# A change to a kernel

A Trainium2 kernel in raw Bass. Each change is traced through the code before it is run; then its result is given, and at the end why.

## The inputs

The reference program's inputs, by name, type and shape:

~~~text
x: float32 [16, 256, 256]
ctx_1024: float32 [16, 256, 256]
mask_BxS2_bk0: bool [16, 256]
mask_1x1xSxS2_ik0: int32 [1, 1, 256, 256]
g_xattn: float32 [4]
g_ffn: float32 [4]
L0_xattn_ln_x_g: float32 [256]
L0_xattn_ln_x_b: float32 [256]
L0_xattn_ln_l_g: float32 [256]
L0_xattn_ln_l_b: float32 [256]
L0_xattn_Wq: float32 [256, 1024]
L0_xattn_Wkv: float32 [256, 2048]
L0_xattn_Wout: float32 [1024, 256]
L0_xattn_ln_o_g: float32 [256]
L0_xattn_ln_o_b: float32 [256]
L0_ffn_Wq: float32 [256, 256]
L0_ffn_bq: float32 [256]
L0_ffn_Wk: float32 [256, 256]
L0_ffn_bk: float32 [256]
L0_ffn_Wv: float32 [256, 256]
L0_ffn_bv: float32 [256]
L0_ffn_Wp: float32 [256, 256]
L0_ffn_bp: float32 [256]
L0_ffn_Wr: float32 [15, 256]
L0_ffn_br: float32 [15]
L0_ffn_Ws: float32 [2, 256]
L0_ffn_bs: float32 [2]
L0_ffn_temperature: float32 [16, 1, 1]
L0_ffn_query_embedding: float32 [16, 1, 16]
L1_xattn_W_out: float32 [256, 256]
L1_xattn_b_out: float32 [256]
L1_ffn_gate_w: float32 [256, 32]
L1_ffn_shared_gate_w: float32 [256, 512]
L1_ffn_shared_up_w: float32 [256, 512]
L1_ffn_shared_down_w: float32 [512, 256]
L1_ffn_routed_gate_w: float32 [32, 256, 512]
L1_ffn_routed_up_w: float32 [32, 256, 512]
L1_ffn_routed_down_w: float32 [32, 512, 256]
L2_xattn_w_sim: float32 [768]
L2_xattn_b_sim: float32 [1]
L2_xattn_W_qv: float32 [1024, 256]
L2_xattn_b_qv: float32 [256]
L2_ffn_Win: float32 [256, 64]
L2_ffn_bin_: float32 [64]
L2_ffn_W1: float32 [64, 16]
L2_ffn_b1: float32 [64, 16]
L2_ffn_W2: float32 [64, 16]
L2_ffn_b2: float32 [64]
L2_ffn_Wout: float32 [64, 256]
L2_ffn_bout: float32 [256]
L3_xattn_w_out: float32 [256, 256]
L3_xattn_b_out: float32 [256]
L3_ffn_router_w: float32 [32, 256]
L3_ffn_router_bias: float32 [32]
L3_ffn_gate_w: float32 [32, 128, 256]
L3_ffn_up_w: float32 [32, 128, 256]
L3_ffn_down_w: float32 [32, 256, 128]
L3_ffn_sgate_w: float32 [512, 256]
L3_ffn_sup_w: float32 [512, 256]
L3_ffn_sdown_w: float32 [256, 512]
~~~

## The kernel

This version passes the check below. Parts that the changes do not touch are left out, as marked.

~~~python
from contextlib import ExitStack
import concourse.bass as bass
from concourse import mybir
P = 128
F32 = mybir.dt.float32
BF16 = mybir.dt.bfloat16
I32 = mybir.dt.int32
U32 = mybir.dt.uint32
U8 = mybir.dt.uint8
ALU = mybir.AluOpType
ACT = mybir.ActivationFunctionType
AX = mybir.AxisListType
# ... lines 13 to 16 left out
HD = 16
# ... lines 18 to 20 left out
class Rotation:
# ... lines 22 to 31 left out
    def count(self, name):
        return self.n[name] // self.slots + 1
    def wait_room(self, pe, name):
        if self.count(name) > 1:
            pe.wait_ge(self.taken(name), self.count(name) - 1)
    def wait_full(self, eng, name):
        eng.wait_ge(self.full(name), self.count(name))
    def wait_taken(self, eng, name):
        eng.wait_ge(self.taken(name), self.count(name))
# ... lines 41 to 58 left out
def build(nc, a, out, B, stages):
    T = 2 * B
    D = 256
    C = D // P
    top = ExitStack()
    with top:
# ... lines 65 to 120 left out
        def roots(pool, widths, asked, given, before=0):
# ... lines 122 to 157 left out
        def narrow_pe(pe, rg, ac, tag, w, queries_ready, values_ready):
# ... lines 159 to 169 left out
            def by_query(g):
                for i in (2 * g, 2 * g + 1):
                    rg.wait_room(pe, (tag, "S", i))
                for t in range(2):
                    for r in range(4):
# ... lines 175 to 178 left out
                        if t == 1 and r % 2 == 1:
                            ins.then_inc(rg.full((tag, "S", 2 * g + r // 2)), 1)
            def by_key(g):
                for i in (2 * g, 2 * g + 1):
                    rg.wait_room(pe, (tag, "T", i))
                masked = "neg_mask_t" in w
                if masked:
                    for r in range(4):
                        s, n = bank("T", g, r)
                        for k in range(2):
                            pe.matmul(ring[:, s, n + 256 * k:n + 256 * k + 256], w["ident_bf"][:], w["neg_mask_t"][:, k, :],
                                      start=(k == 0), stop=False, skip_group_check=True)
                for k in range(2):
                    for r in range(4):
                        s, n = bank("T", g, r)
                        ins = pe.matmul(ring[:, s, n + 256 * k:n + 256 * k + 256],
                                        k_t[SLOT * r:SLOT * r + SLOT, g, k * P:(k + 1) * P], q_t[SLOT * r:SLOT * r + SLOT, g, :],
                                        start=not masked, stop=True, skip_group_check=True)
                        if k == 1 and r % 2 == 1:
                            ins.then_inc(rg.full((tag, "T", 2 * g + r // 2)), 1)
# ... lines 199 to 215 left out
            rg.wait_taken(pe, (tag, "Q", 0))
            by_query(0)
            by_query(1)
            rg.wait_taken(pe, (tag, "Q", 1))
            by_query(2)
            for i in range(4):
                rg.wait_taken(pe, (tag, "S", i))
# ... lines 223 to 226 left out
            for i in range(4, 8):
                rg.wait_taken(pe, (tag, "S", i))
            queries((tag, "Q2", 1), range(2, 4))
            values_ready()
            by_key(1)
            values(0)
            rg.wait_taken(pe, (tag, "Q2", 1))
            by_key(2)
            values(1)
            by_key(3)
# ... lines 237 to 246 left out
        def narrow_act(act, rg, ac, tag, w, scale):
# ... lines 248 to 252 left out
            def weights(i):
# ... lines 254 to 259 left out
                act.activation(probs[:, i % 4, :, :, :].rearrange("p j k n -> p (j k n)"), ring[:, rg.slot(name), :],
                               ACT.Exp, scale=scale).then_inc(rg.taken(name), 1)
# ... lines 262 to 266 left out
            queries((tag, "Q", 0), 0)
            queries((tag, "Q", 1), 2)
            rg.wait_full(act, (tag, "S", 3))
            queries((tag, "Q2", 0), 0)
            rg.wait_full(act, (tag, "S", 7))
# ... lines 272 to 280 left out
        def narrow_maxima(dve, rg, tag, w):
            for i in range(8):
                name = (tag, "S", i)
# ... lines 284 to 289 left out
                if i >= 2:
                    rg.wait_taken(dve, (tag, "S", i - 2))
# ... lines 292 to 329 left out
        def on(b):
            return 0 <= b < B
        if "A" in stages:
            with ExitStack() as ph:
# ... lines 334 to 353 left out
                k_norm, l_norm, o_norm, f_norm, c_norm = norms
# ... lines 355 to 446 left out
                w_order = []
                for i in range(-1, B + 2):
# ... lines 449 to 468 stand in the diff
                    for k in ("f", "c"):
                        n_order += [("cT", b)] * (k == "c")
                        n_order += [(k, "Q", b)] + [(k, "S", b, i) for i in range(8)] + [(k, "Q2", b)] + [(k, "T", b, i) for i in range(8)] + [(k, "O", b)]
                    v_order += [("fxT", b), ("fq", b), ("fv", b), ("f", "av", b, 0), ("f", "av", b, 1), ("f", "HT", b), ("gate", b), ("fp", b)]
                    v_order += [("c", "av", b, 0), ("c", "av", b, 1), ("c", "HT", b), ("cp", b)]
                with Stage() as ctx:
                    wr = Rotation(w_order, 3, [sem(ctx, f"a_w_full{i}") for i in range(3)], [sem(ctx, f"a_w_taken{i}") for i in range(3)])
# ... lines 476 to 508 left out
                    def _(pool):
                        def root(k, norm, count):
                            pool.wait_ge(asked[k], count)
                            pool.tensor_tensor(norm[3][:], norm[2][:], minus_half[:, 0:2], ALU.pow).then_inc(given[k], 1)
                        def scale(w, u, t):
                            pool.wait_ge(inverted, 2 * (PAIRS * w + u) + t + 1)
                            for h in (2 * u, 2 * u + 1):
                                ins = pool.tensor_scalar(wide_p[:, h % 4, t, :], wide_p[:, h % 4, t, :], w_inv[:, t, h:h + 1], 1.0, ALU.mult, ALU.mult)
                            ins.then_inc(weights_scaled, 1)
                        for i in range(-1, B + 2):
                            f = i - 1
                            for u in range(PAIRS):
                                if on(i):
# ... lines 522 to 540 stand in the diff
                        def features(name, w, tile):
                            if name[0] == "lT":
# ... lines 543 to 545 left out
                            wr.wait_room(pe, name)
                            for c in range(C):
# ... lines 548 to 554 stand in the diff
                            name = ("K", w, u)
                            wr.wait_room(pe, name)
# ... lines 557 to 562 stand in the diff
                                ins = pe.matmul(wbank(name)[:, 0:256], wq[:, c, u * P:(u + 1) * P], kv_t[w % 2][:, c, 256:512],
                                                start=(c == 0), stop=(c == C - 1))
                            ins.then_inc(wr.full(name), 1)
                        def scores(w, u, t):
                            if t == 0:
                                wr.wait_taken(pe, ("K", w, u))
                                wr.wait_taken(pe, ("Q", w, u))
                            for j in range(2):
                                wr.wait_room(pe, ("S", w, u, t, j))
                            for j in range(2):
                                name = ("S", w, u, t, j)
# ... lines 574 to 583 left out
                        def weights_by_key(w, u, t):
                            pe.wait_ge(weights_scaled, 2 * (PAIRS * w + u) + t + 1)
                            for h in range(2):
                                name = ("PT", w, u, t, h)
                                wr.wait_room(pe, name)
                                for k in range(4):
                                    ins = pe.transpose(wbank(name)[:, P * k:P * k + P], wide_p[:, (2 * u + h) % 4, t, k * P:(k + 1) * P], ident[:])
                                ins.then_inc(wr.full(name), 1)
                        def pair_values(w, u):
                            name = ("AV", w, u)
                            wr.wait_taken(pe, ("V", w, u))
                            for t in range(2):
                                for h in range(2):
                                    wr.wait_taken(pe, ("PT", w, u, t, h))
# ... lines 598 to 603 left out
                        def wide_out(w, t):
                            name = ("wo", w)
                            if t == 0:
                                for u in range(PAIRS):
                                    wr.wait_taken(pe, ("AV", w, u))
                                wr.wait_room(pe, name)
                            for j in range(PAIRS):
                                ins = pe.matmul(wbank(name)[:, 256 * t:256 * t + 256], wide_t[:, j, t * P:(t + 1) * P], wout[:, j, :],
                                                start=(j == 0), stop=(j == PAIRS - 1), skip_group_check=True)
                            if t == 1:
                                ins.then_inc(wr.full(name), 1)
# ... lines 615 to 667 left out
                        def queries(k, b):
                            pe.wait_ge(queries_ready[k], b + 1)
                            turn_queries((k, "Q", b))
                        def queries_again(k, b):
                            for i in range(8):
                                nr.wait_taken(pe, (k, "S", b, i))
                            turn_queries((k, "Q2", b))
                        def by_query(k, b, g):
                            if g == 0:
                                nr.wait_taken(pe, ("fk", b) if k == "f" else ("cT", b))
                                nr.wait_taken(pe, (k, "Q", b))
                            for i in (2 * g, 2 * g + 1):
                                nr.wait_room(pe, (k, "S", b, i))
                            for t in range(2):
                                for r in range(4):
                                    name = (k, "S", b, 2 * g + r // 2)
# ... lines 684 to 688 left out
                        def by_key(k, b, g):
                            if g == 0:
                                nr.wait_taken(pe, (k, "Q2", b))
                            for i in (2 * g, 2 * g + 1):
                                nr.wait_room(pe, (k, "T", b, i))
                            for m in range(2):
                                for r in range(4):
                                    name = (k, "T", b, 2 * g + r // 2)
                                    n = 512 * (r % 2) + 256 * m
                                    ins = pe.matmul(nslot(name)[:, n:n + 256], k_t[SLOT * r:SLOT * r + SLOT, g, m * P:(m + 1) * P],
                                                    q_t[SLOT * r:SLOT * r + SLOT, g, :], start=True, stop=True, skip_group_check=True)
                                    if m == 1 and r % 2 == 1:
                                        ins.then_inc(nr.full(name), 1)
                        def values_out(k, b, g):
                            name = (k, "av", b, g // 2)
                            if g % 2 == 0:
                                vr.wait_room(pe, name)
                            if k == "f" and g == 0:
                                vr.wait_taken(pe, ("fv", b))
                            for i in (2 * g, 2 * g + 1):
                                nr.wait_taken(pe, (k, "T", b, i))
                            for m in range(2):
                                for r in range(4):
                                    ins = pe.matmul(vbank[SLOT * r:SLOT * r + SLOT, 256 * (g % 2):256 * (g % 2) + 256],
                                                    v_pad[:, m, 4 * g + r, :], probs[:, (2 * g + r // 2) % 4, r % 2, m, :],
                                                    start=(m == 0), stop=(m == 1), skip_group_check=True)
                            if g == 0:
                                ins.then_inc(weights_used, 1)
                            elif g % 2 == 1:
                                ins.then_inc(vr.full(name), 1)
# ... lines 719 to 726 left out
                            nr.wait_taken(pe, (k, "O", b))
                            turn_tiles((k, "HT", b), heads)
# ... lines 729 to 750 stand in the diff
                                    f_rows(("fq", f), f, fq)
                                if p == 13:
                                    f_keys(f)
                                if p == 14:
                                    f_rows(("fv", f), f, fv)
                                if p == 16:
# ... lines 757 to 777 stand in the diff
                                if 36 <= p <= 39:
                                    by_query("c", f, p - 36)
                            if on(i + 1):
                                if p == 32:
                                    features(("lT", i + 1), i + 1, 0)
                                if p == 33:
                                    features(("xT", i + 1), i + 1, 2)
                        for i in range(-1, B + 2):
                            for u in range(PAIRS):
                                nw, nu = pair_after(i, u)
# ... lines 788 to 799 stand in the diff
                                if on(bw):
                                    pair_values(bw, bu)
# ... lines 802 to 810 stand in the diff
                            return bank.rearrange("p (c n) -> p c n", c=2)
                        def features(name, w, column, i):
                            wr.wait_full(act, name)
                            for c in range(C):
                                ins = act.activation(kv_t[w % 2][:, c, column:column + 256], wbank(name)[:, 256 * c:256 * c + 256],
                                                     ACT.Identity, scale=ln_cols[:, 2 * i, c:c + 1], bias=ln_cols[:, 2 * i + 1, c:c + 1])
                            ins.then_inc(wr.taken(name), 1)
                        def exps(w, u, t):
                            for j in range(2):
                                wr.wait_taken(act, ("S", w, u, t, j))
                            for j in range(2):
                                h = 2 * u + j
# ... lines 823 to 832 stand in the diff
                        def values(w, u):
                            name = ("V", w, u)
                            wr.wait_full(act, name)
                            act.activation(v4[u % 2][:].rearrange("p i n -> p (i n)"), wbank(name), ACT.Copy).then_inc(wr.taken(name), 1)
                        def pair_values(w, u):
                            name = ("AV", w, u)
                            wr.wait_full(act, name)
                            if u == 0 and w >= 1:
                                wr.wait_full(act, ("wo", w - 1))
                            act.activation(wide_t[:, u, :], wbank(name)[:, 0:256], ACT.Copy).then_inc(wr.taken(name), 1)
                        def take_weights(w, u, t):
                            name = ("PT", w, u, t, 0)
                            wr.wait_full(act, name)
                            act.activation(wide_pt[:, 0, :, t * P:(t + 1) * P], wbank(name).rearrange("p (k n) -> p k n", k=4),
                                           ACT.Copy).then_inc(wr.taken(name), 1)
# ... lines 848 to 853 left out
                        def narrow_exps(k, b, g):
                            for i in (2 * g, 2 * g + 1):
                                name = (k, "T", b, i)
                                nr.wait_full(act, name)
                                if g == 2:
                                    act.wait_ge(weights_used, 2 * b + (2 if k == "c" else 1))
                                elif g == 3:
                                    vr.wait_full(act, (k, "av", b, 0))
                                act.activation(probs[:, i % 4, :, :, :].rearrange("p j k n -> p (j k n)"), nslot(name), ACT.Exp,
                                               scale=HD ** -0.5 if k == "c" else 1.0).then_inc(nr.taken(name), 1)
                        def values_out(k, b, n):
                            name = (k, "av", b, n)
                            vr.wait_full(act, name)
                            act.activation(o_t[:, 2 * n:2 * n + 2, :].rearrange("p g n -> p (g n)"), vbank, ACT.Copy).then_inc(vr.taken(name), 1)
# ... lines 868 to 878 left out
                            nr.wait_full(act, ("cT", b))
                            act.activation(k_t[:].rearrange("p g n -> p (g n)"), nslot(("cT", b)), ACT.Copy).then_inc(nr.taken(("cT", b)), 1)
# ... lines 881 to 912 stand in the diff
                            if on(i + 1):
                                if p == 32:
                                    features(("lT", i + 1), i + 1, 0, 0)
                                if p == 33:
                                    features(("xT", i + 1), i + 1, 256, 1)
                        for i in range(-1, B + 2):
# ... lines 919 to 932 stand in the diff
                                if on(bw):
                                    pair_values(bw, bu)
# ... lines 935 to 943 stand in the diff
                        def xb(b, t):
                            return x_all[:, 2 * b + t, :]
# ... lines 946 to 953 left out
                        def norm_give(norm, k, count, src, dst):
                            dve.wait_ge(given[k], count)
# ... lines 956 to 962 left out
                        def mask_scores(w, u, t):
                            for j in range(2):
                                name = ("S", w, u, t, j)
# ... lines 966 to 972 left out
                        def take_weights(w, u, t):
                            name = ("PT", w, u, t, 1)
# ... lines 975 to 985 stand in the diff
                            for t in range(2):
# ... lines 987 to 1026 left out
                        def maxima(k, b, g):
                            for i in (2 * g, 2 * g + 1):
                                name = (k, "S", b, i)
# ... lines 1030 to 1075 left out
                        def c_queries_out(b):
                            norm_give(c_norm, "c", b + 1, lambda t: xb(b, t), lambda t: q_pad[:, t, :, 0:HD])
# ... lines 1078 to 1083 left out
                                                               in1=xb(b, t), op0=ALU.mult, op1=ALU.add)
                            ins.then_inc(vr.taken(("cp", b)), 1)
# ... lines 1086 to 1096 stand in the diff
                                    wide_give(f)
                                    norm_ask(f_norm, "f", lambda t: xb(f, t))
                                if p == 10:
                                    norm_give(f_norm, "f", f + 1, lambda t: xb(f, t), lambda t: f_normed[:, t, :]).then_inc(f_ready, 1)
# ... lines 1101 to 1108 left out
                                    f_values_in(f)
                                if p == 15:
# ... lines 1111 to 1130 stand in the diff
                            if on(w):
# ... lines 1132 to 1145 stand in the diff
                        for i in range(-1, B + 2):
                            for u in range(PAIRS):
# ... lines 1148 to 1155 left out
                                if on(i):
                                    invert_sums(i, u, 1)
# ... lines 1158 to 1166 stand in the diff
            GT = 4
            G = T // GT
            GN = 2 if G % 2 == 0 else 1
            I = HW // P
            NB = E + (K * N - E) // P
# ... lines 1172 to 1175 left out
            with ExitStack() as ph:
                def s_(name, shape, dt=F32, where=ph):
                    return sb(where, f"{tag}_{name}", shape, dt)
                slots = s_("slots", [P, K, T], U32)
                shares = s_("shares", [P, K, T])
                block_expert = s_("block_expert", [1, NB], I32)
                token_idx = s_("token_idx", [P, NB], U32)
                with ExitStack() as pr:
# ... lines 1184 to 1212 left out
                    with ExitStack() as pz:
                        xl = s_("xl", [P, GN * GT, D], F32, pz)
                        with nc.Fori(0, G // GN) as g, Stage() as ctx:
# ... lines 1216 to 1230 left out
                            def _(dve):
# ... lines 1232 to 1237 left out
                                for u in range(GN):
                                    ac.wait_full(dve, ("lg", u))
                                    lg = acc[:, ac.slot(("lg", u)), 0:GT * E].rearrange("p (t e) -> p t e", t=GT)
                                    if K == 1:
# ... lines 1242 to 1244 left out
                                if K == 1:
# ... lines 1246 to 1269 left out
                            def _(act):
# ... lines 1271 to 1276 left out
                                if K == 1:
# ... lines 1278 to 1281 left out
                            def _(sp):
                                sp.wait_ge(rows_ready if K == 1 else normed_ready, 1 if K == 1 else GN)
                                sp.dma_start(x_rows.rearrange("(g t p) d -> g p t d", t=GN * GT, p=P)[bass.ds(g, 1)].rearrange("o p t d -> (o p) t d"),
                                             (xl if K == 1 else xn)[:]).then_inc(stored, 16)
                                sp.wait_ge(stored, 16)
                    with ExitStack() as pz:
# ... lines 1288 to 1291 left out
                        chosen = s_("chosen", [P, K, T, E], F32, pz)
# ... lines 1293 to 1296 left out
                        count = s_("count", [P, T, E], F32, pz)
# ... lines 1298 to 1302 left out
                        slotf = s_("slotf", [P, K, T], F32, pz)
# ... lines 1304 to 1308 left out
                        with Stage() as ctx:
# ... lines 1310 to 1336 left out
                            def _(act):
                                if K > 1:
# ... lines 1339 to 1342 left out
                            def _(dve):
# ... lines 1344 to 1352 left out
                                for k in range(K):
# ... lines 1354 to 1356 left out
                                if K == 1:
                                    dve.tensor_copy(pairs[:], chosen[:, 0, :, :]).then_inc(pairs_ready, 1)
                                    dve.memset(shares[:], 1.0)
                                else:
                                    link(dve.tensor_tensor(pos[:], chosen[:, 0, :, :], chosen[:, 1, :, :], ALU.add))
                                    for k in range(2, K):
                                        last = k == K - 1
# ... lines 1364 to 1373 left out
                                    link(dve.tensor_tensor(exps[:, :, 0:K], exps[:, :, 0:K], sums[:, 1, :].unsqueeze(2).to_broadcast([P, T, K]), ALU.mult))
                                    link(dve.tensor_reduce(sums[:, 2, :], exps[:, :, 0:K], AX.X, ALU.add))
                                    link(dve.tensor_scalar(sums[:, 2, :], sums[:, 2, :], 1e-12, None, ALU.max))
                                    link(dve.reciprocal(sums[:, 3, :], sums[:, 2, :]))
                                    for k in range(K):
                                        ins = dve.tensor_tensor(shares[:, k, :], exps[:, :, k], sums[:, 3, :], ALU.mult)
                                link(ins) if K > 1 else None
                                dve.wait_ge(ranked, 1)
                                link(dve.tensor_copy(count[:].rearrange("p t e -> p (t e)"), ring[:, 1, 0:TE]))
                                dve.tensor_copy(pos[:].rearrange("p t e -> p (t e)"), ring[:, 0, 0:TE])
                                for e in range(E):
                                    ins = dve.tensor_tensor_scan(incl[:, :, e], onesf[:, 0:T], count[:, :, e], 0.0, ALU.mult, ALU.add)
# ... lines 1386 to 1405 left out
                    with ExitStack() as pz:
# ... lines 1407 to 1417 left out
                        with nc.Fori(0, G // GN) as g, Stage() as ctx:
# ... lines 1419 to 1426 left out
                            def _(pool):
# ... lines 1428 to 1432 left out
                                pool.wait_ge(placed, 16 * GN * GT * K)
# ... lines 1434 to 1612 left out
                with ExitStack() as pz:
# ... lines 1614 to 1619 left out
                    with nc.Fori(0, T // CT) as g, Stage() as ctx:
# ... lines 1621 to 1626 left out
                        def _(pool):
# ... lines 1628 to 1634 left out
                            for i in range(min(YB, CT * K)):
                                pool.wait_ge(gathered[i], 16 * ((CT * K - 1 - i) // YB + 1))
                        @block.vector
                        def _(dve):
# ... lines 1639 to 1649 left out
                            dve.wait_ge(added, CT * K)
# ... lines 1651 to 1653 left out
        if "C" in stages:
            with ExitStack() as ph:
                cb = [sb(ph, f"c_cb{i}", [P, 2, D]) for i in range(3)]
                x_norm = [sb(ph, "c_x_" + n, [P] + s) for n, s in (("st", [2, 6]), ("mv", [2, 2]), ("base", [2]), ("rstd", [2]))]
                f_norm = [sb(ph, "c_f_" + n, [P] + s) for n, s in (("st", [2, 6]), ("mv", [2, 2]), ("base", [2]), ("rstd", [2]))]
# ... lines 1659 to 1756 left out
                with Stage() as ctx:
# ... lines 1758 to 1790 left out
                    def _(pool):
                        def root(norm, asked, given, b):
                            pool.wait_ge(asked, b + 1)
                            pool.tensor_tensor(norm[3][:], norm[2][:], minus_half[:, 0:2], ALU.pow).then_inc(given, 1)
# ... lines 1795 to 1802 left out
                    def _(pe):
# ... lines 1804 to 1927 left out
                        def n_by_query(b, g):
                            for i in (2 * g, 2 * g + 1):
                                nr.wait_room(pe, ("S", b, i))
# ... lines 1931 to 1988 left out
                        for i in range(-4, B + 1):
# ... lines 1990 to 1997 left out
                            if on(n):
                                nr.wait_taken(pe, ("cT", n))
                                nr.wait_taken(pe, ("Q", n))
# ... lines 2001 to 2015 left out
                            if on(n):
                                n_by_query(n, 3)
                                for s in range(8):
                                    nr.wait_taken(pe, ("S", n, s))
# ... lines 2020 to 2065 left out
                    def _(act):
# ... lines 2067 to 2116 left out
                        def n_exps(b, i):
# ... lines 2118 to 2123 left out
                            act.activation(probs[:, i % 4, :, :, :].rearrange("p j k n -> p (j k n)"), nslot(name), ACT.Exp,
                                           scale=D ** -0.5).then_inc(nr.taken(name), 1)
# ... lines 2126 to 2131 left out
                        for i in range(-4, B + 1):
# ... lines 2133 to 2141 left out
                            if on(n):
                                nr.wait_full(act, ("S", n, 7))
# ... lines 2144 to 2185 left out
                    def _(dve):
# ... lines 2187 to 2269 left out
                        def n_maxima(b, i):
# ... lines 2271 to 2273 left out
                            if i >= 2:
                                nr.wait_taken(dve, ("S", b, i - 2))
                            elif b >= 1:
                                nr.wait_taken(dve, ("S", b - 1, 6 + i))
# ... lines 2278 to 2293 left out
                        for i in range(-4, B + 1):
# ... lines 2295 to 2318 left out
                            if on(f1):
                                norm_give(f_norm, f_given, f1, lambda t: f_normed[:, t, :]).then_inc(f_ready, 1)
# ... lines 2321 to 2409 left out
~~~

## The check

Each version is built for the chip and then run in the instruction-level simulator with its race detector on. The run must end, and the outputs must be finite and agree with the reference within bounds. A version can fail by a data race, a semaphore race, a deadlock, NaN or inf, wrong values, a read of memory that it has not written, or a refusal by the build. The simulator fills memory that was never written with NaN and refuses most reads of bytes that still belong to an earlier tile.

## Change 1, to the kernel above

~~~diff
--- before.py
+++ after.py
@@ -449,20 +449,14 @@
                     for u in range(PAIRS):
                         nw, nu = pair_after(i, u)
                         bw, bu = pair_before(i, u)
-                        w_order += [("S", i, u, t, j) for t in range(2) for j in range(2)] * on(i)
-                        if u == 1 and on(i - 1):
-                            w_order.insert(len(w_order) - 2 * on(i), ("wo", i - 1))
-                        w_order += [("K", nw, nu), ("Q", nw, nu)] * on(nw)
+                        w_order += [("S", i, u, 0, j) for j in range(2)] * on(i) + [("K", nw, nu)] * on(nw)
+                        w_order += [("wo", i - 1)] * (u == 1 and on(i - 1))
+                        w_order += [("S", i, u, 1, j) for j in range(2)] * on(i) + [("Q", nw, nu)] * on(nw)
                         w_order += [("V", i, u)] * on(i)
+                        w_order += [("lT", i + 1)] * (u == 6 and on(i + 1))
                         w_order += [("AV", bw, bu)] * on(bw)
-                        w_order += [("PT", i, u, 0, h) for h in range(2)] * on(i)
-                        w_order += [("PT", i, u, 1, h) for h in range(2)] * on(i)
-                        if u == 6 and on(i + 1):
-                            at = len(w_order)
-                            for step, count in (("PT", 4 * on(i)), ("AV", 1 * on(bw))):
-                                at -= count
-                            w_order.insert(at, ("lT", i + 1))
-                            w_order.insert(at + 1 + on(bw), ("xT", i + 1))
+                        w_order += [("xT", i + 1)] * (u == 6 and on(i + 1))
+                        w_order += [("PT", i, u, t, h) for t in range(2) for h in range(2)] * on(i)
                 n_order, v_order = [], []
                 for b in range(B):
                     n_order += [("fk", b)]
@@ -522,19 +516,18 @@
                                     scale(i, u, 0)
                                 if u == 1 and on(f):
                                     root("o", o_norm, f + 1)
+                                if u == 6 and on(f):
+                                    root("c", c_norm, f + 1)
+                                if on(i):
+                                    scale(i, u, 1)
+                                if u == 1 and on(f):
+                                    root("f", f_norm, f + 1)
                                 if u == 2 and on(f):
                                     pool.wait_ge(asked["q"], f + 1)
                                     pool.tensor_tensor(rstd[:], base[:], minus_half[:], ALU.pow).then_inc(given["q"], 1)
                                 if u == 4 and on(i + 1):
                                     root("k", k_norm, i + 2)
                                     root("l", l_norm, 2 * (i + 1) + 1)
-                                if u == 6 and on(f):
-                                    root("c", c_norm, f + 1)
-                                if on(i):
-                                    scale(i, u, 1)
-                                if u == 1 and on(f):
-                                    root("f", f_norm, f + 1)
-                                if u == 4 and on(i + 1):
                                     root("l", l_norm, 2 * (i + 1) + 2)
                     @block.tensor
                     def _(pe):
@@ -548,7 +541,7 @@
                                 for t in range(2):
                                     ins = pe.transpose(wbank(name)[:, 256 * c + P * t:256 * c + P * t + P], normed[:, tile + t, c * P:(c + 1) * P], ident[:])
                             ins.then_inc(wr.full(name), 1)
-                        def keys_queries(w, u):
+                        def keys(w, u):
                             if u == 0:
                                 wr.wait_taken(pe, ("lT", w))
                                 wr.wait_taken(pe, ("xT", w))
@@ -557,6 +550,7 @@
                             for c in range(C):
                                 ins = pe.matmul(wbank(name), wkv[:, c, u * P:(u + 1) * P], kv_t[w % 2][:, c, :], start=(c == 0), stop=(c == C - 1))
                             ins.then_inc(wr.full(name), 1)
+                        def pair_queries(w, u):
                             name = ("Q", w, u)
                             wr.wait_room(pe, name)
                             for c in range(C):
@@ -729,22 +723,23 @@
                         def beside(i, p):
                             f, c0 = i - 1, i - 2
                             if on(c0):
-                                if p == 0:
+                                if p == 1:
                                     queries_again("c", c0)
-                                if 1 <= p <= 4:
-                                    by_key("c", c0, p - 1)
                                 if 2 <= p <= 5:
-                                    values_out("c", c0, p - 2)
-                                if p == 6:
+                                    by_key("c", c0, p - 2)
+                                if 3 <= p <= 6:
+                                    values_out("c", c0, p - 3)
+                                if p == 7:
                                     turn_out("c", c0)
-                                if p == 7:
+                                if p == 8:
                                     turn_heads("c", c0)
                                 if p == 9:
                                     vr.wait_taken(pe, ("c", "HT", c0))
                                     project(("cp", c0), w1)
                             if on(f):
-                                if p in (5, 6):
-                                    wide_out(f, p - 5)
+                                if p == 5:
+                                    wide_out(f, 0)
+                                    wide_out(f, 1)
                                 if p == 11:
                                     f_turn(f)
                                 if p == 12:
@@ -757,21 +752,21 @@
                                     queries("f", f)
                                 if 17 <= p <= 20:
                                     by_query("f", f, p - 17)
-                                if p == 21:
+                                if p == 22:
                                     queries_again("f", f)
-                                if 22 <= p <= 25:
-                                    by_key("f", f, p - 22)
                                 if 23 <= p <= 26:
-                                    values_out("f", f, p - 23)
-                                if p == 27:
+                                    by_key("f", f, p - 23)
+                                if 24 <= p <= 27:
+                                    values_out("f", f, p - 24)
+                                if p == 28:
                                     turn_out("f", f)
-                                if p == 28:
+                                if p == 29:
                                     turn_heads("f", f)
-                                if p == 29:
+                                if p == 30:
                                     f_gate(f)
-                                if p == 30:
+                                if p == 31:
                                     project(("fp", f), fp)
-                                if p == 31:
+                                if p == 32:
                                     c_keys(f)
                                 if p == 35:
                                     queries("c", f)
@@ -788,12 +783,14 @@
                                 bw, bu = pair_before(i, u)
                                 if on(i):
                                     scores(i, u, 0)
+                                if on(nw):
+                                    keys(nw, nu)
                                 beside(i, 5 * u)
                                 if on(i):
                                     scores(i, u, 1)
+                                if on(nw):
+                                    pair_queries(nw, nu)
                                 beside(i, 5 * u + 1)
-                                if on(nw):
-                                    keys_queries(nw, nu)
                                 if on(i):
                                     values(i, u)
                                 beside(i, 5 * u + 2)
@@ -802,9 +799,8 @@
                                 beside(i, 5 * u + 3)
                                 if on(i):
                                     weights_by_key(i, u, 0)
+                                    weights_by_key(i, u, 1)
                                 beside(i, 5 * u + 4)
-                                if on(i):
-                                    weights_by_key(i, u, 1)
                     @block.scalar
                     def _(act):
                         def halves(bank):
@@ -823,10 +819,11 @@
                                 ins = act.activation(wide_p[:, h % 4, t, :], wide_p[:, h % 4, t, :], ACT.Exp, scale=-1.0,
                                                      bias=row_min[:, h, t:t + 1], accum_out=row_sum[:, t, h:h + 1])
                             ins.then_inc(weights_ready, 1)
-                        def keys_queries(w, u):
+                        def keys(w, u):
                             name = ("K", w, u)
                             wr.wait_full(act, name)
                             act.activation(qk[u % 2][:, 256:768], wbank(name), ACT.Copy).then_inc(wr.taken(name), 1)
+                        def pair_queries(w, u):
                             name = ("Q", w, u)
                             wr.wait_full(act, name)
                             act.activation(qk[u % 2][:, 0:256], wbank(name)[:, 0:256], ACT.Copy).then_inc(wr.taken(name), 1)
@@ -881,32 +878,32 @@
                         def beside(i, p):
                             f, c0 = i - 1, i - 2
                             if on(c0):
-                                if p == 0:
+                                if p == 1:
                                     nr.wait_full(act, ("c", "S", c0, 7))
                                     turn_queries(("c", "Q2", c0))
-                                if 1 <= p <= 4:
-                                    narrow_exps("c", c0, p - 1)
-                                if p in (4, 5):
-                                    values_out("c", c0, p - 4)
-                                if p == 7:
+                                if p in (5, 6):
+                                    values_out("c", c0, p - 5)
+                                if 2 <= p <= 5:
+                                    narrow_exps("c", c0, p - 2)
+                                if p == 8:
                                     copy_tiles(("c", "HT", c0), heads_t[:])
                             if on(f):
                                 if p == 11:
                                     copy_tiles(("fxT", f), x_t[:])
                                 if p == 16:
                                     turn_queries(("f", "Q", f))
-                                if p == 21:
+                                if p == 22:
                                     nr.wait_full(act, ("f", "S", f, 7))
                                     turn_queries(("f", "Q2", f))
-                                if 22 <= p <= 25:
-                                    narrow_exps("f", f, p - 22)
-                                if p in (25, 26):
-                                    values_out("f", f, p - 25)
-                                if p == 28:
+                                if p in (26, 27):
+                                    values_out("f", f, p - 26)
+                                if 23 <= p <= 26:
+                                    narrow_exps("f", f, p - 23)
+                                if p == 29:
                                     copy_tiles(("f", "HT", f), heads_t[:])
-                                if p == 29:
+                                if p == 31:
                                     gate_weights(f)
-                                if p == 31:
+                                if p == 32:
                                     c_keys(f)
                                 if p == 35:
                                     turn_queries(("c", "Q", f))
@@ -919,14 +916,16 @@
                             for u in range(PAIRS):
                                 nw, nu = pair_after(i, u)
                                 bw, bu = pair_before(i, u)
+                                if on(nw):
+                                    keys(nw, nu)
                                 if on(i):
                                     exps(i, u, 0)
                                 beside(i, 5 * u)
+                                if on(nw):
+                                    pair_queries(nw, nu)
                                 if on(i):
                                     exps(i, u, 1)
                                 beside(i, 5 * u + 1)
-                                if on(nw):
-                                    keys_queries(nw, nu)
                                 if on(i):
                                     values(i, u)
                                 beside(i, 5 * u + 2)
@@ -935,9 +934,8 @@
                                 beside(i, 5 * u + 3)
                                 if on(i):
                                     take_weights(i, u, 0)
+                                    take_weights(i, u, 1)
                                 beside(i, 5 * u + 4)
-                                if on(i):
-                                    take_weights(i, u, 1)
                     @block.vector
                     def _(dve):
                         link = chain(dve, linked)
@@ -975,11 +973,12 @@
                             wr.wait_full(dve, name)
                             dve.tensor_copy(wide_pt[:, 1, :, t * P:(t + 1) * P], wbank(name).rearrange("p (k n) -> p k n", k=4))\
                                .then_inc(wr.taken(name), 1)
-                        def wide_ask(b):
+                        def wide_take(b):
                             name = ("wo", b)
                             wr.wait_full(dve, name)
                             dve.tensor_copy(wide_o[:].rearrange("p t n -> p (t n)"), wbank(name)).then_inc(wr.taken(name), 1)
-                            wr.wait_taken(dve, name)
+                        def wide_ask(b):
+                            wr.wait_taken(dve, ("wo", b))
                             norm_ask(o_norm, "o", lambda t: wide_o[:, t, :])
                             add_bias(b, ln_o[:, 1, :])
                         def wide_give(b):
@@ -1086,11 +1085,13 @@
                         def beside(i, p):
                             f, c0, w = i - 1, i - 2, i + 1
                             if on(c0):
-                                if p == 6:
+                                if p == 7:
                                     divide_heads("c", c0)
                                 if p == 9:
                                     c_add(c0)
                             if on(f):
+                                if p == 5:
+                                    wide_take(f)
                                 if p == 7:
                                     wide_ask(f)
                                 if p == 8:
@@ -1111,20 +1112,19 @@
                                     f_queries_out(f)
                                 if 17 <= p <= 20:
                                     maxima("f", f, p - 17)
-                                if p == 27:
+                                if p == 28:
                                     divide_heads("f", f)
-                                if p == 28:
+                                if p == 29:
                                     c_values_in(f)
-                                if p == 29:
+                                if p == 30:
                                     gate_in(f)
-                                if p == 30:
+                                if p == 32:
                                     gate_out(f)
-                                if p == 31:
                                     f_add(f)
                                     norm_ask(c_norm, "c", lambda t: xb(f, t))
-                                if p == 33:
+                                if p == 34:
                                     c_queries_out(f)
-                                if p == 34:
+                                if p == 35:
                                     add_bias(f, rows[:, 4, :])
                                 if 36 <= p <= 39:
                                     maxima("c", f, p - 36)
@@ -1132,14 +1132,16 @@
                                 if p == 22:
                                     dve.wait_ge(context_loaded[w % 3], 16 * (w // 3 + 1))
                                     norm_ask(k_norm, "k", lambda t: cb[w % 3][:, t, :])
+                                if p == 23:
                                     norm_ask(l_norm, "l", lambda t: xb(w, t))
                                 if p == 24:
                                     norm_give(k_norm, "k", w + 1, lambda t: cb[w % 3][:, t, :], lambda t: normed[:, t, :]).then_inc(context_normed, 1)
+                                if p == 25:
                                     link(norm_give(l_norm, "l", 2 * w + 1, lambda t: xb(w, t), lambda t: normed[:, 2 + t, :]))
                                     norm_ask(l_norm, "l", lambda t: normed[:, 2 + t, :])
-                                if p == 25:
+                                if p == 26:
                                     dve.tensor_scalar(neg_keys[w % 2][:, 0:256], mask_u8[:, w, :], FLT_MAX, -FLT_MAX, ALU.mult, ALU.add)
-                                if p == 26:
+                                if p == 27:
                                     norm_give(l_norm, "l", 2 * w + 2, lambda t: normed[:, 2 + t, :], lambda t: normed[:, 2 + t, :])\
                                         .then_inc(latents_normed, 1)
                                     dve.wait_ge(latents_normed, w + 1)
@@ -1158,9 +1160,8 @@
                                 beside(i, 5 * u + 3)
                                 if on(i):
                                     take_weights(i, u, 0)
+                                    take_weights(i, u, 1)
                                 beside(i, 5 * u + 4)
-                                if on(i):
-                                    take_weights(i, u, 1)
         def expert_layer(tag, K, HW, gate, w_route, bias, w_shared, w_experts):
             N = T * P
             E = w_experts.shape[0]
~~~

### Trace

1. The diff, hunk by hunk.
- `w_order`: a new order of the names that share three PSUM slots. K moves between the two S pairs, `wo` follows K, and Q follows the second pair. `lT` and `xT` go around AV, and all PT come last.
- Pool: `root("c")` and `root("f")` move. `q`, `k` and both `l` roots now follow `scale(i, u, 1)`.
- PE: `keys_queries` is split into `keys` and `pair_queries`. Most of the narrow steps in `beside` move one p later. Both `wide_out` halves run at p 5, and both `weights_by_key` run before p 5u+4.
- ACT: the same split. `values_out` now precedes `narrow_exps`, and `gate_weights` moves to 31.
- DVE: `wide_take` is cut out of `wide_ask`. Gate, add, norm and mask steps move, and both `take_weights` run before 5u+4.

2. Does PE fill in `w_order` order? A middle trip of `w_order` gives S0 S1 K S2 S3 Q V AV P0 P1 P2 P3, twelve names. PE runs `scores(i, u, 0)`, `keys`, `beside(5u)`, `scores(i, u, 1)`, `pair_queries`, `beside(5u+1)`, `values`, `beside(5u+2)`, `pair_values`, `beside(5u+3)`, then both `weights_by_key`. That is the same order. At u=1, `wide_out` is in `beside(5)`, after K and before S2, as listed. At u=6, `features` for `lT` is at p 32 (after V, before AV) and for `xT` at p 33 (after AV, before PT), as listed. At i=-1 the list is lT, xT, K, Q. At i=B it is AV(B-1,7), then `wo`, if `pair_before` steps back one pair; its body is not printed. Both agree with PE.

3. Can the three slots stick? A fill at index n needs index n-3 taken. Plain trip: S2 needs S0 (DVE), S3 needs S1, Q needs K, V needs S2, AV needs S3, P0 needs Q, P1 needs V, P2 needs AV, P3 needs P0. ACT takes in the order K, Q, V, AV, P(0,0), P(1,0), and each is filled before PE needs the room. `exps(u, 0)` follows K on ACT and waits only for S0 and S1 taken by DVE.
 With u=1, `wo` needs S0, S2 needs S1, S3 needs K and Q needs `wo`. DVE takes `wo` in `wide_take` at p 5, and S2 and S3 can be filled without it, so either placing of the second `mask_scores` works.
 With u=6, lT needs S3, AV needs Q, xT needs V, P0 needs lT, P1 needs AV, P2 needs xT, P3 needs P0. ACT takes V, lT, AV, xT, P0 in that order. No cycle.

4. Does a take or increment get mixed between engines? One slot's `taken` is raised by ACT or DVE, but the next fill follows `wait_room`, so the takes on a slot are strictly alternated with fills. `wide_ask` waits later on the taken count of `wo`. That count may have grown, and a count already reached stays reached.

5. Buffers under the earlier K copy. ACT writes `qk[(u + 1) % 2][:, 256:768]` for the next pair at the start of trip u. The last readers of that half are the scores of u-1. K's matmuls were issued after them, and the Trainium skill states that matmuls complete in program order, so `wait_full` on K covers the reads. `scores(w, u, 0)` waits for both K and Q taken, so the split loses no wait.
 `wide_t`: `wait_full(act, ("wo", w - 1))` at u==0 remains. AV(w,0) comes in trip u=1 after `wo`, so the wait can be met.

6. `wide_out` halves share one bank, and the second half's `start` clears written-bits over the bank. The Trainium skill says bits are cleared, not data; half 0 has already had its last j, so nothing more accumulates there. Closed.

7. `wide_take` copies to `wide_o` at p 5; `norm_ask` reads it at p 7. A same-engine read after write needs a wait, and `wr.wait_taken(dve, ("wo", b))` still stands in front of the read.

8. Pool waits in order, so each root is a deadlock candidate.
 - u=1: scale 0, root o (asked at p 7), scale 1 (`invert_sums(i, u, 1)` stands before p 8), root f (asked at p 8, used at p 10). `wide_give` at p 8 needs root o only. Holds.
 - u=2: q now follows scale 1. Its result would be needed by `f_queries_out` at p 15, after the inversion of trip 2. The line that asks is left out.
 - u=4: scale 0, scale 1, k (asked p 22), l (p 23), l again (p 25). DVE's `take_weights(4, ...)` before p 24 need both scales, which Pool issues first. k is given at 24 and l at 25, before the second ask. Pool then waits for p 25 before `scale(5, 0)`, and nothing DVE does up to p 25 needs that scale.
 - u=6: scale 0, root c, scale 1. c is asked at p 32, before `invert_sums(i, 6, 1)`, and used at p 34 after both PT. Holds.

9. Narrow attention, f: `by_key` g at 23+g, `values_out` g at 24+g; ACT `narrow_exps` g at 23+g. g=2 on ACT at 25 waits `weights_used` from `values_out` 0 at 24. g=3 at 26 waits av0 full, filled at 25. ACT's copy of av0 at 26 now comes first, and needs only that fill. PE's `values_out` 2 at 26 needs av0 taken, which ACT does at the head of 26. `values_out` 3 at 27 needs T6 and T7 taken at ACT 26, then av1 is copied at 27. The c copies at 2 to 6 repeat this, and the orders in `n_order` and `v_order` are kept (c ends with cp at 9, f starts at 11).

10. Does the tail of f hold? PE: O 28, HT 29, gate 30, fp 31. DVE: divide 28, `c_values_in` 29, `gate_in` 30, `gate_out` and `f_add` 32. ACT: HT 29, `gate_weights` 31. `c_values_in` follows DVE's divide, so it follows the last f `values_out`. If `gate_in` waited for `gate_weights`, DVE at 30 would block S(6,1), `exps(6, 1)` and so ACT 31, a cycle. The bodies are left out; the names and the step order in, weights, out point the other way.

11. `gate_out` and `f_add` are now adjacent on DVE. Is a read after write bared? Before the change, at i=B `on(i)` is false, so p 30 and p 31 already had no score work between them there; any needed link must lie in the left-out bodies. `norm_ask` after `f_add` was adjacent before too. The k and l norm sets are separate buffers, and `link(norm_give(...))` still precedes the second l ask.

12. Weighing. The riskiest new access is the early K copy into `qk`, closed by `wait_full` on K behind the older scores. The riskiest ordering is the slot rotation, which agrees on PE, ACT and DVE at every special trip. What remains open are left-out bodies (gate, q). The forecast is that the version will pass, with a deadlock the likeliest failure otherwise.

Verdict before the run: it passes the check (chance of passing: 80 in 100).

### Result

The version passed the check. It also gave the right result on a Trainium2 chip.

## Why change 1 passed

A near version deadlocked:

~~~text
DeadlockException: Deadlock detected!
simulate(): machine quiescent with 61 timeline(s) still parked — deadlock:
  core 0 I-16049: parked on SemWait { wait: SyncWait { sync_type: semaphore, id: 109, ant_name: Some("a_w_full2"), wait_mode: sem_ge_imm, wait_value: Some(40), wait_reg: None }, receive_overhead_ns: 8 }
  core 0 I-1809: parked on SemWait { wait: SyncWait { sync_type: semaphore, id: 112, ant_name: Some("a_w_taken2"), wait_mode: sem_ge_imm, wait_value: Some(39), wait_reg: None }, receive_overhead_ns: 29 }
[cut]
~~~

From that version to this one:

~~~diff
--- before.py
+++ after.py
@@ -738,6 +738,7 @@
                                     project(("cp", c0), w1)
                             if on(f):
-                                if p in (5, 6):
-                                    wide_out(f, p - 5)
+                                if p == 5:
+                                    wide_out(f, 0)
+                                    wide_out(f, 1)
                                 if p == 11:
                                     f_turn(f)
@@ -973,9 +974,10 @@
                             dve.tensor_copy(wide_pt[:, 1, :, t * P:(t + 1) * P], wbank(name).rearrange("p (k n) -> p k n", k=4))\
                                .then_inc(wr.taken(name), 1)
-                        def wide_ask(b):
+                        def wide_take(b):
                             name = ("wo", b)
                             wr.wait_full(dve, name)
                             dve.tensor_copy(wide_o[:].rearrange("p t n -> p (t n)"), wbank(name)).then_inc(wr.taken(name), 1)
-                            wr.wait_taken(dve, name)
+                        def wide_ask(b):
+                            wr.wait_taken(dve, ("wo", b))
                             norm_ask(o_norm, "o", lambda t: wide_o[:, t, :])
                             add_bias(b, ln_o[:, 1, :])
@@ -1089,4 +1091,6 @@
                                     c_add(c0)
                             if on(f):
+                                if p == 5:
+                                    wide_take(f)
                                 if p == 7:
                                     wide_ask(f)
~~~

The place that could most easily have broken is `wo`. `w_order` lists it after K and before the second S pair, so in a u=1 trip the names run S0 S1 K `wo` S2 S3 Q. With three slots, Q reuses the slot of `wo`, and `wait_room` for Q waits until `wo` is taken.

In the near version `wide_out(f, 1)`, which alone increments `wr.full(name)`, runs at p 6. PE calls `pair_queries` before `beside(i, 5 * u + 1)`, which is p 6. PE therefore waits in Q's `wait_room` for a take that needs a fill standing later in its own queue.

The message fits. Counting the printed list from i=-1, `wo` of the trip i=1 is index 116: slot 2, count 39. Q is index 119: slot 2, count 40. So `a_w_taken2` at 39 is likely PE's wait for room, and `a_w_full2` at 40 likely ACT's wait for Q.

Here `wide_out(f, 0)` and `wide_out(f, 1)` both run at p 5, before S2, and `wide_take` releases the slot at p 5 on DVE. The PE move breaks the printed cycle; that move without the earlier take is not run. The rule comes from the code: a fill waits for the take three places back, so the names that share a slot must be filled in list order.

The trace in hindsight. The forecast was right. Steps 2 and 3 decided it: step 2 puts `wide_out` "after K and before S2", and step 3 finds "Q needs `wo`" with the take at p 5. The breach of the first is what stopped the near version, whose second half fills `wo` only after Q's wait; whether the later take alone would stop it is not run.



Step 8 left open the line that asks for `q`, and step 10 weighed `gate_in` against `gate_weights` by names and step order; both rest on left-out bodies. The pass settles both doubts for the simulator: neither wait stuck. Step 5 also reads `qk` as the scores' operand, whose matmul lines are left out.

To carry over. When a rotation's list is reordered or a fill is split over program points, check on the filling engine that the increment of each name is issued before the `wait_room` of the name that reuses its slot, special trips such as u=1 included.
